# A change to a kernel

A Trainium2 kernel in raw Bass. Each change is traced through the code before it is run; then its result is given, and at the end why.

## The inputs

From the reference program:

~~~python
kernel_name = 'mk_adaln_attn_ffn_d1_seqx_r4_2ea6de'
~~~

The reference program's inputs, by name, type and shape:

~~~text
x: float32 [8, 256, 1024]
itok_B_0_23: int32 [8]
itok_B_3_7: int32 [8]
L0_cond_W: float32 [1024, 1024]
L0_cond_b: float32 [1024]
L0_cond_lora_As: float32 [32, 1024, 16]
L0_cond_lora_Bs: float32 [32, 16, 1024]
L0_attn_w_q: float32 [1024, 1024]
L0_attn_w_k: float32 [1024, 256]
L0_attn_w_v: float32 [1024, 256]
L0_attn_w_o: float32 [1024, 1024]
L0_cond2_weight: float32 [8, 1024, 1024]
L0_ffn_router_w: float32 [4, 1024]
L0_ffn_A: float32 [4, 16, 1024]
L0_ffn_B: float32 [4, 1024, 16]
~~~

## The kernel

This version passes the check below. Parts that the changes do not touch are left out, as marked.

~~~python
from contextlib import ExitStack
import numpy as np
import concourse.bass as bass
from concourse import mybir
P = 128
B, T, D = 8, 256, 1024
KT = D // P
H, G, HD = 32, 8, 32
HG = H // G
NKV = G * HD
NQKV = D + 2 * NKV
R = 16
LORA_SCALE = 2.0
E = 4
ER = E * R
EC = ER + E
FFN_SCALE = 4.0
T2 = 2 * T
PAIRS = B // 2
ATT_SCALE = float(HD) ** -0.5
F32 = mybir.dt.float32
F32R = mybir.dt.float32r
I32 = mybir.dt.int32
ACT = mybir.ActivationFunctionType
ALU = mybir.AluOpType
AX = mybir.AxisListType
BLOCKS = ["k0", "q0", "q1", "q2", "v0", "v1", "q3", "k1", "q4", "q5", "q6", "q7"]
NB = len(BLOCKS)
CHUNKS = 3
CB = NB // CHUNKS
# ... lines 31 to 33 left out
def f(ap):
    return ap.bitcast(F32)
BASE = 16512
WQ = BASE
SMALL = WQ + NB * 2 * D * 4
R0 = SMALL + 1024
R1 = R0 + 32768
R2 = R1 + 22528
class Stage:
    pass
def placer(nc):
    def at(name, shape, dt, offset):
        return nc.alloc_sbuf_tensor_at(name, shape, dt, offset=offset)
    return at
def fold_stage(nc, sem, at, ctx, wq, id_sb, idx_sb, ones, W, Wqkv, bias, lora_BT, ident, idx, idx2_sb, idx2,
# ... lines 49 to 60 left out
    psF = ctx.enter_context(nc.psum_tensor("psF", [P, 8, 512], F32))
# ... lines 62 to 76 left out
    def by_batch(ap):
        return ap.rearrange("p k b r -> p b k r")
    def bank(j, m):
        return (m + 2 * j) % 8
    def sync(sp, ahead):
        def load_q(j, k):
            sp.dma_start(q_raw[:, k], Wqkv[k * P:(k + 1) * P, j * 512:(j + 1) * 512]).then_inc(q_landed[k], 16)
        for k in range(KT):
            load_q(0, k)
            sp.dma_start(w_raw[:, k], W[k * P:(k + 1) * P]).then_inc(w_landed[k], 16)
            if k == 0:
                sp.dma_start(idx_sb[:], idx).then_inc(idx_landed, 16)
                sp.dma_start(idx2_sb[:], idx2).then_inc(idx_landed, 16)
            if k == 1:
                sp.dma_start(id_sb[:], ident).then_inc(id_landed, 16)
                sp.dma_start(bias_sb[:], bias).then_inc(bias_landed, 16)
        for j in range(CHUNKS):
            if j + 1 < CHUNKS:
                sp.wait_ge(acc_done, 2 * KT * (j + 1))
                for k in range(KT):
                    sp.wait_ge(b_used, KT * j + k + 1)
                    load_q(j + 1, k)
            else:
                ahead(sp)
            cols = slice(j * 512, (j + 1) * 512)
            sp.wait_ge(bp_done, j + 1)
            for part in range(2):
                sp.dma_start(b_scratch[part, :, cols], f(bp[:, part])).then_inc(bp_stored, 16)
            sp.wait_ge(brow_done, j + 1)
            sp.dma_start(bb_scratch[:, cols], f(brow[:])).then_inc(brow_stored, 16)
    def gpsimd(pool):
        pool.memset(ones[:], 1.0).then_inc(ones_set, 1)
        pool.wait_ge(idx_landed, 32)
        for b in range(B):
            slot = pool.value_load(idx_sb[0:1, b:b + 1], min_val=0, max_val=31)
            pool.dma_start(bt_raw[:, b], lora_BT[bass.ds(slot, 1)].rearrange("s p k r -> p (s k) r")
                           ).then_inc(bt_landed, 16)
    def scalar(act, ahead):
        def split_q(j, k):
            act.wait_ge(q_landed[k], 16 * (j + 1))
            nc.scalar.activation(q_hi[:, k], q_raw[:, k], ACT.Copy).then_inc(q_hi_done, 1)
        for k in range(KT):
            split_q(0, k)
            act.wait_ge(w_landed[k], 16)
            nc.scalar.activation(w_hi[:, k], w_raw[:, k], ACT.Copy).then_inc(w_hi_done, 1)
        act.wait_ge(bt_landed, 16 * B)
        nc.scalar.activation(by_batch(bt_hi[:]), bt_raw[:], ACT.Copy).then_inc(bt_hi_done, 1)
        for j in range(CHUNKS):
            if j == CHUNKS - 1:
                ahead(act, False)
            for m in range(KT):
                act.wait_ge(tile_done, KT * j + m + 1)
                nc.scalar.activation(wq[:, CB * j:CB * (j + 1), 0, m * P:(m + 1) * P],
                                     psF[:, bank(j, m)].rearrange("p (u c) -> p u c", u=CB),
                                     ACT.Copy).then_inc(tile_hi, 1)
            if j + 1 < CHUNKS:
                for k in range(KT):
                    split_q(j + 1, k)
            else:
                ahead(act, True)
            act.wait_ge(b_used, KT * (j + 1))
            if j:
                act.wait_ge(bp_stored, 32 * j)
            nc.scalar.activation(bp[:, 0], psF[:, bank(j, 0)], ACT.Copy).then_inc(bp_hi_done, 1)
            act.wait_ge(bias_done, j + 1)
            nc.scalar.activation(brow[:], psF[0:2, bank(j, 1)], ACT.Copy).then_inc(brow_hi_done, 1)
    def vector(dve, ahead):
        def split_q(j, k):
            dve.wait_ge(q_hi_done, KT * j + k + 1)
            dve.tensor_tensor(q_lo[:, k], q_raw[:, k], f(q_hi[:, k]), ALU.subtract).then_inc(q_lo_done, 1)
        def accumulate(j):
            if j:
                dve.wait_ge(brow_stored, 16 * j)
            else:
                dve.wait_ge(bias_landed, 16)
            for k in range(KT):
                dve.wait_ge(q_lo_done, KT * j + k + 1)
                for part, q in enumerate((q_hi, q_lo)):
                    n = 2 * (KT * j + k) + part
                    if k == 0 and part == 0:
                        dve.tensor_scalar(acc[:], f(q[:, k]), bias_sb[:, k:k + 1], None, ALU.mult).then_inc(acc_done, 1)
                    else:
                        dve.wait_ge(acc_done, n)
                        dve.scalar_tensor_tensor(acc[:], f(q[:, k]), bias_sb[:, k:k + 1], acc[:],
                                                 ALU.mult, ALU.add).then_inc(acc_done, 1)
        for k in range(KT):
            split_q(0, k)
            dve.wait_ge(w_hi_done, k + 1)
            dve.tensor_tensor(w_lo[:, k], w_raw[:, k], f(w_hi[:, k]), ALU.subtract).then_inc(w_lo_done, 1)
        dve.wait_ge(bt_hi_done, 1)
        dve.tensor_tensor(by_batch(bt_lo[:]), bt_raw[:], by_batch(f(bt_hi[:])), ALU.subtract).then_inc(bt_lo_done, 1)
        dve.wait_ge(id_landed, 16)
        for j in range(CHUNKS):
            accumulate(j)
            if j == CHUNKS - 1:
                ahead(dve, False)
            for m in range(KT):
                dve.wait_ge(tile_hi, KT * j + m + 1)
                units, cols = slice(CB * j, CB * (j + 1)), slice(m * P, (m + 1) * P)
                dve.tensor_tensor(wq[:, units, 1, cols], psF[:, bank(j, m)].rearrange("p (u c) -> p u c", u=CB),
                                  f(wq[:, units, 0, cols]), ALU.subtract).then_inc(tile_lo, 1)
            if j + 1 < CHUNKS:
                for k in range(KT):
                    split_q(j + 1, k)
            else:
                ahead(dve, True)
            dve.wait_ge(bp_hi_done, j + 1)
            dve.tensor_tensor(bp[:, 1], psF[:, bank(j, 0)], f(bp[:, 0]), ALU.subtract).then_inc(bp_done, 1)
            dve.wait_ge(brow_hi_done, j + 1)
            dve.scalar_tensor_tensor(brow[:], f(brow[:]), id_sb[0:2, 1:2], psF[0:2, bank(j, 1)],
                                     ALU.mult, ALU.subtract).then_inc(brow_done, 1)
    def tensor(pe):
        for j in range(CHUNKS):
            for k in range(KT):
                if j == 0:
                    pe.wait_ge(w_lo_done, k + 1)
                pe.wait_ge(q_lo_done, KT * j + k + 1)
                for m in range(KT):
                    if j and k == 0:
                        if m < 6:
                            pe.wait_ge(tile_lo, KT * (j - 1) + m + 3)
                        elif m == 6:
                            pe.wait_ge(bp_done, j)
                        else:
                            pe.wait_ge(brow_done, j)
                    for i, (w, q) in enumerate(((w_hi, q_hi), (w_hi, q_lo), (w_lo, q_hi))):
                        mm = pe.matmul(psF[:, bank(j, m)], w[:, k, m * P:(m + 1) * P], q[:, k],
                                       start=(k == 0 and i == 0), stop=(k == KT - 1 and i == 2))
                    if k == KT - 1:
                        mm.then_inc(tile_done, 1)
                if j == CHUNKS - 1 and k < KT - 1:
                    mm.then_inc(w_used, 1)
            if j == 0:
                pe.wait_ge(bt_lo_done, 1)
            pe.wait_ge(tile_lo, KT * j + 1)
            for k in range(KT):
                for i, (b, q) in enumerate(((bt_hi, q_hi), (bt_hi, q_lo), (bt_lo, q_hi))):
                    mm = pe.matmul(psF[:, bank(j, 0)], b[:, k].rearrange("p b r -> p (b r)"), q[:, k],
                                   start=(k == 0 and i == 0), stop=(k == KT - 1 and i == 2))
                mm.then_inc(b_used, 1)
            if j == 0:
                pe.wait_ge(ones_set, 1)
            pe.wait_ge(tile_lo, KT * j + 2)
            pe.wait_ge(acc_done, 2 * KT * (j + 1))
            pe.matmul(psF[0:2, bank(j, 1)], ones[:, 0:2], acc[:], start=True, stop=True).then_inc(bias_done, 1)
    st.sync, st.gpsimd, st.scalar, st.vector, st.tensor = sync, gpsimd, scalar, vector, tensor
    return st
WORK = [
    (["v0"], ["q1:0-4"]),
    (["q1:4-8"], ["v1"]),
    (["v2"], ["q2:0-4"]),
    (["q2:4-8"], ["v3"]),
    (["q3:0-4"], ["q3:4-6"]),
    (["q3:6-8", "k1:0-2"], ["k1:2-4"]),
    (["k1:4-8"], ["q4:0-2"]),
    (["q4:2-8"], ["q5:0-2"]),
    (["q5:2-5"], ["q5:5-6"]),
    (["q5:6-8", "q6:0-1"], ["q6:1-2"]),
    (["q6:2-5"], ["q6:5-6"]),
    (["q6:6-8", "q7:0-1"], ["q7:1-2"]),
    (["q7:2-5"], ["q7:5-6"]),
    (["q7:6-8"], []),
    (["+u", "+k0:0-5"], ["+k0:5-8", "+q0:0-1"]),
    (["+q0:1-8"], []),
]
SEQ = ["u", "k0", "q0", "v0", "q1", "v1", "v2", "q2", "v3", "q3", "k1", "q4", "q5", "q6", "q7"]
NS = len(SEQ)
SEQ_DVE = [u for u in SEQ if u[0] != "v"]
ND = len(SEQ_DVE)
STEPS = 2 * G
N = PAIRS * STEPS
def work(n, part):
    for w in WORK[n % STEPS][part] if n < N else []:
        p = n // STEPS + (w[0] == "+")
        u, _, ks = w.lstrip("+").partition(":")
        first, end = (int(v) for v in ks.split("-")) if ks else (0, KT)
        if p < PAIRS:
            yield p, u, first, end
def finished(n, part):
    return [(p, u) for p, u, _, end in work(n, part) if end == KT]
def unit(p, u):
    return NS * p + SEQ.index(u)
def dve_unit(p, u):
    return ND * p + SEQ_DVE.index(u)
def attend_stage(nc, sem, at, ctx, wq, id_sb, idx_sb, ones, nmax, nmax_parts, before, ahead, xT, lora_A, b_scratch,
                 bb_scratch, oT):
    KK = 2
    TILES = 4
    st = Stage()
    x = at("x_hl", [P, KT, 2, T2], F32R, R0)
    x_raw = at("x_raw", [P, 4, T2], F32, R1)
    a_stack = at("a_stack", [P, 2, KT, 4 * R], F32R, R1 + 8192)
    u_t = at("u_t", [32, T2], F32, R1 + 12288)
    a_raw = at("a_raw", [P, 2, KT, R], F32, R1 + 12288)
    u_stack = at("u_stack", [98, T2], F32R, R1 + 14336)
    b_stack = at("b_stack", [98, NQKV], F32R, R1 + 16384)
    k_stack = at("k_stack", [98, 2, G, T], F32R, R2)
    q_stack = at("q_stack", [98, 2, 2, HG, T], F32R, R2 + 16384)
    probs = at("probs", [P, 2, KK, HG * T], F32, R2 + 32768)
    v_sb = at("v_sb", [P, 2, KK, G, HD], F32, R2 + 49152)
    nmax_rows = at("nmax_rows", [16, 2, P], F32, R2 + 53248)
    o_sb = at("o_sb", [P, 2, T], F32, R2 + 54272)
    rden = at("rden", [P, T], F32, R2 + 56320)
    psP = ctx.enter_context(nc.psum_tensor("psP", [P, 2, 512], F32))
    psS = ctx.enter_context(nc.psum_tensor("psS", [P, 2, 512], F32))
    psT = ctx.enter_context(nc.psum_tensor("psT", [P, 2, 512], F32))
    psO = ctx.enter_context(nc.psum_tensor("psO", [P, 2, T], F32))
    psM = ctx.enter_context(nc.psum_tensor("psM", [P, 512], F32))
# ... lines 285 to 289 left out
    proj_done, proj_act, proj_dve = sem("proj_done"), sem("proj_act"), sem("proj_dve")
    half_hi = sem("half_hi")
    k_dup = [sem(f"k_dup{j}") for j in range(2)]
    q_dup = [sem(f"q_dup{j}") for j in range(2)]
    s_done, s_max = sem("s_done"), sem("s_max")
    nmax_hi, nmax_lo = sem("nmax_hi"), sem("nmax_lo")
    turned, rows_done, rows_landed = sem("turned"), sem("rows_done"), sem("rows_landed")
    st_done, exp_done = sem("st_done"), sem("exp_done")
    pv_done, rden_done, o_copied = sem("pv_done"), sem("rden_done"), sem("o_copied")
    o_stored = [sem(f"o_stored{i}") for i in range(2)]
    st.proj_done, st.proj_act, st.proj_dve, st.s_max = proj_done, proj_act, proj_dve, s_max
    st.exp_done, st.pv_done, st.o_copied, st.o_stored = exp_done, pv_done, o_copied, o_stored
    def both(ap):
        return ap.rearrange("p (b t) -> p b t", b=2)
    def where(n):
        s = n % STEPS
        return n // STEPS, s // 2, s % 2, (s // 2) % 2
    def bank(p, u):
        return unit(p, u) % 2
    def load_x(sp, p, k):
        sp.dma_start(both(x_raw[:, k % 4]), xT[2 * p:2 * p + 2, :, k].rearrange("b p t -> p b t")
                     ).then_inc(x_landed[k % 4], 16)
    def split_x_hi(act, p, k):
        act.wait_ge(x_landed[k % 4], 16 * (2 * p + k // 4 + 1))
        if p:
            act.wait_ge(x_used, KT * (p - 1) + k + 1)
        elif k < KT - 1:
            act.wait_ge(before.w_used, k + 1)
        else:
            act.wait_ge(before.tile_done, CHUNKS * KT)
        nc.scalar.activation(x[:, k, 0], x_raw[:, k % 4], ACT.Copy).then_inc(x_hi_done, 1)
    def split_x_lo(dve, p, k):
        dve.wait_ge(x_hi_done, KT * p + k + 1)
        dve.tensor_tensor(x[:, k, 1], x_raw[:, k % 4], f(x[:, k, 0]), ALU.subtract).then_inc(x_lo_done, 1)
    def split_a_hi(act, p):
        act.wait_ge(a_landed, 32 * (p + 1))
        if p == 0:
            act.wait_ge(filled, 1)
        for c in range(2):
            ins = nc.scalar.activation(a_stack[:, c, :, c * R:(c + 1) * R], a_raw[:, c], ACT.Copy)
        ins.then_inc(a_hi_done, 1)
    def split_a_lo(dve, p):
        dve.wait_ge(a_hi_done, p + 1)
        for c in range(2):
            ins = dve.tensor_tensor(a_stack[:, c, :, (2 + c) * R:(3 + c) * R], a_raw[:, c],
                                    f(a_stack[:, c, :, c * R:(c + 1) * R]), ALU.subtract)
        ins.then_inc(a_lo_done, 1)
# ... lines 337 to 342 left out
    def ahead_scalar(act, last):
        for k in [KT - 1] if last else range(KT - 1):
            split_x_hi(act, 0, k)
        if not last:
            split_a_hi(act, 0)
    def ahead_vector(dve, last):
        for k in [KT - 1] if last else range(KT - 1):
            split_x_lo(dve, 0, k)
        if not last:
            split_a_lo(dve, 0)
    def sync(sp):
        def load_b(p):
            if p:
                sp.wait_ge(proj_done, unit(p, "u"))
            for part, row in ((0, 0), (1, 32), (0, 64)):
                sp.dma_start(f(b_stack[row:row + 32]), b_scratch[part, 32 * p:32 * p + 32]).then_inc(b_landed, 16)
            sp.dma_start(f(b_stack[96:98]), bb_scratch).then_inc(b_landed, 16)
        def double(p, u):
            j = int(u[1:] or 0)
            if u[0] in "qk":
                sp.wait_ge(proj_act, unit(p, u) + 1)
            if u[0] == "q":
                sp.dma_start(f(q_stack[64:96, j % 2]), f(q_stack[0:32, j % 2])).then_inc(q_dup[j % 2], 16)
            elif u[0] == "k":
                sp.dma_start(f(k_stack[32:64, :, 4 * j:4 * j + 4]),
                             f(k_stack[0:32, :, 4 * j:4 * j + 4])).then_inc(k_dup[j], 16)
        def step(n):
            p, g, c, slot = where(n)
            s = n % STEPS
            for part in range(2):
                for unit_ in finished(n, part):
                    double(*unit_)
            if n < N:
                sp.wait_ge(rows_done, n + 1)
                for part in range(2):
                    sp.dma_start(f(q_stack[96 + part:97 + part, slot, c].rearrange("p h t -> p (h t)")),
                                 nmax_rows[8 * part:8 * part + 8, n % 2]).then_inc(rows_landed, 16)
            if n >= 2:
                po, go, co, _ = where(n - 2)
                sp.wait_ge(o_copied, n - 1)
                sp.dma_start(oT[2 * po + co, :, go], o_sb[:, n % 2]).then_inc(o_stored[n % 2], 16)
            if n < N and p + 1 < PAIRS:
                if s == 2:
                    for k in range(4):
                        sp.wait_ge(x_lo_done, KT * p + k + 5)
                        load_x(sp, p + 1, k)
                if s == 12:
                    for k in range(4, KT):
                        sp.wait_ge(x_lo_done, KT * (p + 1) + k - 3)
                        load_x(sp, p + 1, k)
                if s == 13:
                    load_b(p + 1)
            ahead.sync(sp, n)
        sp.wait_ge(before.bp_stored, 32 * CHUNKS)
        sp.wait_ge(before.brow_stored, 16 * CHUNKS)
        load_b(0)
        for u in ("k0", "q0"):
            double(0, u)
        for n in range(N + 2):
            step(n)
    def gpsimd(pool):
        def load_a(p):
            for c in range(2):
                slot = pool.value_load(idx_sb[0:1, 2 * p + c:2 * p + c + 1], min_val=0, max_val=31)
                pool.dma_start(a_raw[:, c], lora_A[bass.ds(slot, 1)].rearrange("s p k r -> p (s k) r")
                               ).then_inc(a_landed, 16)
        pool.wait_ge(before.w_used, 6)
        load_a(0)
        pool.memset(f(a_stack[:]), 0.0).then_inc(filled, 1)
        pool.wait_ge(filled, 1)
        pool.memset(f(u_stack[96:98]), -1.0).then_inc(filled, 1)
        pool.wait_ge(filled, 2)
        pool.wait_ge(before.bias_done, CHUNKS)
        pool.memset(f(k_stack[96:98]), 1.0).then_inc(filled, 1)
        for p in range(1, PAIRS):
            pool.wait_ge(u_lo_done, p)
            load_a(p)
        ahead.gpsimd(pool)
    def scalar(act):
        def copy_u(p):
            act.wait_ge(proj_done, unit(p, "u") + 1)
            nc.scalar.activation(u_t[:], psP[32:64, bank(p, "u")], ACT.Copy).then_inc(proj_act, 1)
            act.wait_ge(proj_dve, dve_unit(p, "u") + 1)
            nc.scalar.activation(u_stack[0:32], u_t[:], ACT.Copy, scale=LORA_SCALE).then_inc(u_hi_done, 1)
            act.wait_ge(u_hi_done, p + 1)
            nc.scalar.activation(u_stack[32:64], f(u_stack[0:32]), ACT.Copy).then_inc(u_dup_done, 1)
        def copy_heads(p, u, to):
            act.wait_ge(proj_done, unit(p, u) + 1)
            for h in range(HG):
                ins = nc.scalar.activation(to(h), both(psP[32 * h:32 * h + 32, bank(p, u)]), ACT.Copy)
                if h == 1:
                    ins.then_inc(half_hi, 1)
            ins.then_inc(proj_act, 1)
        def copy_k(p, j):
            if p:
                act.wait_ge(st_done, TILES * (STEPS * (p - 1) + 8 * (j + 1)))
            copy_heads(p, f"k{j}", lambda i: k_stack[0:32, :, 4 * j + i])
        def copy_q(p, g):
            read_by = STEPS * p + 2 * g - 3
            if read_by >= 0:
                act.wait_ge(st_done, TILES * (read_by + 1))
            copy_heads(p, f"q{g}", lambda h: q_stack[0:32, g % 2, :, h])
        def copy_v(p, t):
            c = t // 2
            act.wait_ge(proj_done, unit(p, f"v{t}") + 1)
            if p:
                act.wait_ge(pv_done, STEPS * p + c - 1)
            nc.scalar.activation(v_sb[:, c, t % 2], psP[:, bank(p, f"v{t}"), 0:NKV].rearrange("p (g d) -> p g d", g=G),
                                 ACT.Copy).then_inc(proj_act, 1)
        def evacuate(p, u):
            if u == "u":
                copy_u(p)
            else:
                {"k": copy_k, "q": copy_q, "v": copy_v}[u[0]](p, int(u[1]))
        def exp(n, i):
            act.wait_ge(st_done, TILES * n + i + 1)
            if i == 0 and n >= 2:
                act.wait_ge(pv_done, n - 1)
            nc.scalar.activation(probs[:, n % 2, i % 2, (i // 2) * 512:(i // 2 + 1) * 512], psT[:, i % 2],
                                 ACT.Exp, scale=ATT_SCALE).then_inc(exp_done, 1)
        def step(n):
            p, s = n // STEPS, n % STEPS
            for unit_ in finished(n, 0):
                if unit_[1] == "u":
                    evacuate(*unit_)
            if 1 <= n <= N:
                exp(n - 1, 0)
                exp(n - 1, 1)
            if s == 13 and p + 1 < PAIRS:
                for k in range(4, KT):
                    split_x_hi(act, p + 1, k)
            for unit_ in finished(n, 0):
                if unit_[1] != "u":
                    evacuate(*unit_)
            for unit_ in finished(n, 1):
                if unit_[1][0] == "v":
                    evacuate(*unit_)
            if 1 <= n <= N:
                exp(n - 1, 2)
                exp(n - 1, 3)
            if n < N:
                act.wait_ge(turned, n + 1)
                nc.scalar.activation(nmax_rows[:, n % 2], psM[0:16, 0:P], ACT.Copy).then_inc(rows_done, 1)
            for unit_ in finished(n, 1):
                if unit_[1][0] != "v":
                    evacuate(*unit_)
            if n < N and p + 1 < PAIRS:
                if s == 8:
                    split_a_hi(act, p + 1)
                if s == 12:
                    for k in range(4):
                        split_x_hi(act, p + 1, k)
            ahead.scalar(act, n)
        act.wait_ge(filled, 3)
        for u in ("u", "k0", "q0"):
            evacuate(0, u)
        for n in range(N + 2):
            step(n)
    def vector(dve):
        def lows(p, u, to, hi):
            for h in range(HG):
                if h == 0:
                    dve.wait_ge(half_hi, 10 * p + [v for v in SEQ if v[0] in "qk"].index(u) + 1)
                if h == 2:
                    dve.wait_ge(proj_act, unit(p, u) + 1)
                ins = dve.tensor_tensor(to(h), both(psP[32 * h:32 * h + 32, bank(p, u)]), f(hi(h)), ALU.subtract)
            ins.then_inc(proj_dve, 1)
        def evacuate(p, u):
            j = int(u[1:] or 0)
            if u == "u":
                dve.wait_ge(proj_act, unit(p, "u") + 1)
                dve.tensor_tensor(u_t[:], psP[0:32, bank(p, "u")], u_t[:], ALU.add).then_inc(proj_dve, 1)
                dve.wait_ge(u_hi_done, p + 1)
                dve.scalar_tensor_tensor(u_stack[64:96], u_t[:], LORA_SCALE, f(u_stack[0:32]),
                                         ALU.mult, ALU.subtract).then_inc(u_lo_done, 1)
            elif u[0] == "k":
                lows(p, u, lambda i: k_stack[64:96, :, 4 * j + i], lambda i: k_stack[0:32, :, 4 * j + i])
            elif u[0] == "q":
                lows(p, u, lambda h: q_stack[32:64, j % 2, :, h], lambda h: q_stack[0:32, j % 2, :, h])
        def maxima(n, i):
            hp, qt = i // 2, i % 2
            dve.wait_ge(s_done, TILES * n + i + 1)
            dve.tensor_reduce(nmax[:, n % 2, 2 * hp:2 * hp + 2, qt], psS[:, i % 2].rearrange("p (h k) -> p h k", h=2),
                              AX.X, ALU.max, negate=True).then_inc(s_max, 1)
        def split_maxima(n):
            flat = nmax[:, n % 2].rearrange("p h q -> p (h q)")
            dve.wait_ge(s_max, TILES * (n + 1))
            dve.tensor_copy(nmax_parts[:, n % 2, 0:8], flat).then_inc(nmax_hi, 1)
            dve.wait_ge(nmax_hi, n + 1)
            dve.tensor_tensor(nmax_parts[:, n % 2, 8:16], flat, f(nmax_parts[:, n % 2, 0:8]),
                              ALU.subtract).then_inc(nmax_lo, 1)
        def normalise(n):
            dve.wait_ge(pv_done, n + 1)
            dve.reciprocal(rden[:], psO[:, 1]).then_inc(rden_done, 1)
            if n >= 2:
                dve.wait_ge(o_stored[n % 2], 16 * (n // 2))
            dve.wait_ge(rden_done, n + 1)
            dve.tensor_tensor(o_sb[:, n % 2], psO[:, 0], rden[:], ALU.mult).then_inc(o_copied, 1)
        def step(n):
            p, s = n // STEPS, n % STEPS
            if n < N:
                maxima(n, 0)
                maxima(n, 1)
            for unit_ in finished(n, 0):
                if unit_[1] == "u":
                    evacuate(*unit_)
            if n < N:
                maxima(n, 2)
                maxima(n, 3)
                split_maxima(n)
            if s == 13 and p + 1 < PAIRS:
                for k in range(4, KT):
                    split_x_lo(dve, p + 1, k)
            for unit_ in finished(n, 0):
                if unit_[1] != "u":
                    evacuate(*unit_)
            if n >= 2:
                normalise(n - 2)
            for unit_ in finished(n, 1):
                evacuate(*unit_)
            if n < N and p + 1 < PAIRS:
                if s == 8:
                    split_a_lo(dve, p + 1)
                if s == 12:
                    for k in range(4):
                        split_x_lo(dve, p + 1, k)
            ahead.vector(dve, n)
        dve.wait_ge(filled, 3)
        for u in ("u", "k0", "q0"):
            evacuate(0, u)
        for n in range(N + 2):
            step(n)
    def tensor(pe):
        def free(p, u):
            i = unit(p, u) - 2
            if i >= 0:
                pe.wait_ge(proj_act, i + 1)
                q, v = i // NS, SEQ[i % NS]
                if v in SEQ_DVE:
                    pe.wait_ge(proj_dve, dve_unit(q, v) + 1)
            else:
                pe.wait_ge(before.tile_lo, CHUNKS * KT)
        def project_u(p):
            free(p, "u")
            pe.wait_ge(a_lo_done, p + 1)
            out = psP[0:64, bank(p, "u")]
            for c in range(2):
                cols = slice(c * T, (c + 1) * T)
                for k in range(KT):
                    if c == 0:
                        pe.wait_ge(x_lo_done, KT * p + k + 1)
                    if k == 0:
                        pe.matmul(out[:, cols], a_stack[:, c, k], x[:, k, 0, cols], start=True, stop=False)
                    pe.matmul(out[0:32, cols], a_stack[:, c, k, 0:32], x[:, k, 1, cols], start=False, stop=False,
                              skip_group_check=True)
                    if k:
                        mm = pe.matmul(out[:, cols], a_stack[:, c, k], x[:, k, 0, cols], start=False,
                                       stop=(k == KT - 1))
            mm.then_inc(proj_done, 1)
        def low_rank_ready(p):
            pe.wait_ge(b_landed, 64 * (p + 1))
            pe.wait_ge(u_dup_done, p + 1)
            pe.wait_ge(u_lo_done, p + 1)
        def project(p, u, first, end):
            if first == 0:
                free(p, u)
            i = BLOCKS.index(u)
            out = psP[:, bank(p, u)]
            for k in range(first, end):
                for n_, (w, part) in enumerate(((0, 0), (0, 1), (1, 0))):
                    mm = pe.matmul(out, wq[:, i, w, k * P:(k + 1) * P], x[:, k, part],
                                   start=(k == 0 and n_ == 0), stop=False)
                if u == "q7":
                    mm.then_inc(x_used, 1)
            if end == KT:
                if u == "k0":
                    low_rank_ready(p)
                pe.matmul(out, b_stack[:, i * P:(i + 1) * P], u_stack[:], start=False, stop=True).then_inc(proj_done, 1)
        def project_v(p, t):
# ... lines 622 to 628 left out
            pe.matmul(out, u_stack[:, toks], b_stack[:, i * P:(i + 2) * P], start=False, stop=True).then_inc(proj_done, 1)
        def run_work(n, part):
            for p, u, first, end in work(n, part):
                if u == "u":
                    project_u(p)
                elif u[0] == "v":
                    project_v(p, int(u[1]))
                else:
                    project(p, u, first, end)
        def scores(n, i):
            p, g, c, slot = where(n)
            hp, qt = i // 2, i % 2
            if i == 0:
                if n == 0:
                    pe.wait_ge(filled, 3)
                pe.wait_ge(proj_dve, dve_unit(p, f"q{g}") + 1)
                pe.wait_ge(q_dup[slot], 16 * (4 * p + g // 2 + 1))
                if g % 4 == 0:
                    pe.wait_ge(k_dup[g // 4], 16 * (p + 1))
            if n or i >= 2:
                pe.wait_ge(s_max, TILES * n + i - 1)
            for j in range(2):
                mm = pe.matmul(psS[:, i % 2, j * T:(j + 1) * T], q_stack[0:96, slot, c, 2 * hp + j, qt * P:(qt + 1) * P],
                               k_stack[0:96, c, g], start=True, stop=True)
            mm.then_inc(s_done, 1)
        def scores_t(n, i):
            p, g, c, slot = where(n)
            hp, kt = i // 2, i % 2
            if i == 0:
                pe.wait_ge(rows_landed, 32 * (n + 1))
            if n or i >= 2:
                pe.wait_ge(exp_done, TILES * n + i - 1)
            pe.matmul(psT[:, kt], k_stack[0:98, c, g, kt * P:(kt + 1) * P],
                      q_stack[0:98, slot, c, 2 * hp:2 * hp + 2].rearrange("p h t -> p (h t)"),
                      start=True, stop=True).then_inc(st_done, 1)
        def outputs(n):
            p, g, c, _ = where(n)
            pe.wait_ge(exp_done, TILES * (n + 1))
            if n:
                pe.wait_ge(o_copied, n)
            if g == 0:
                pe.wait_ge(proj_act, unit(p, f"v{2 * c + 1}") + 1)
            for half in range(2):
                for kt in range(KK):
                    for h in range(HG):
                        mm = pe.matmul(psO[HD * h:HD * h + HD, half], ones[:] if half else v_sb[:, c, kt, g],
                                       probs[:, n % 2, kt, h * T:(h + 1) * T], start=(kt == 0), stop=(kt == KK - 1))
            mm.then_inc(pv_done, 1)
        def turn(n):
            pe.wait_ge(nmax_lo, n + 1)
            pe.transpose(psM[0:16, 0:P], f(nmax_parts[:, n % 2]), id_sb[:]).then_inc(turned, 1)
        def step(n):
            for part in range(2):
                if n < N:
                    scores(n, 2 * part)
                    scores(n, 2 * part + 1)
                run_work(n, part)
                if 1 <= n <= N:
                    scores_t(n - 1, 2 * part)
                    scores_t(n - 1, 2 * part + 1)
            if n >= 2:
                outputs(n - 2)
            if n < N:
                turn(n)
        project_u(0)
        project(0, "k0", 0, KT)
        project(0, "q0", 0, KT)
        for n in range(N + 2):
            step(n)
    st.ahead_sync, st.ahead_scalar, st.ahead_vector = ahead_sync, ahead_scalar, ahead_vector
    st.sync, st.gpsimd, st.scalar, st.vector, st.tensor = sync, gpsimd, scalar, vector, tensor
    return st
def finish_stage(nc, sem, at, ctx, wq, id_sb, idx_sb, before, ahead, xT, oT, Wo, cond2, RA, ffn_B, outT):
    RAW, SPLIT = 4, 2
    ROWS_AT = [[0], [1], [2], [3], [4], [5], [6, 7], []]
    YT = KT // 2
    CH = 16
# ... lines 706 to 723 left out
    psW = ctx.enter_context(nc.psum_tensor("psW", [P, 2, 512], F32))
    psG = ctx.enter_context(nc.psum_tensor("psG", [P, 2, 512], F32))
    psY = ctx.enter_context(nc.psum_tensor("psY", [P, 2, 512], F32))
    psX = ctx.enter_context(nc.psum_tensor("psX", [P, 2, 512], F32))
# ... lines 728 to 745 left out
    stored = sem("stored")
    def o_part(c, part):
        return wq[:, 8 + 2 * c + part].rearrange("p w (k t) -> p (w k) t", t=T)
    def o_land(c):
        return o_raw[:, c, 1]
    def load_o(sp, n):
        if n >= 2:
            sp.wait_ge(wo_done, KT * (n - 1))
        sp.dma_start(o_land(n % 2), oT[n]).then_inc(o_landed, 16)
    def ahead_sync(sp, n):
        if n == N - 3:
            sp.wait_ge(before.proj_done, PAIRS * NS)
            for k in range(KT):
                sp.dma_start(wo_raw[:, k, 1], Wo[k * P:(k + 1) * P]).then_inc(wo_landed[k], 16)
            sp.dma_start(ra_raw[:], RA).then_inc(const_landed, 16)
            for i in range(2):
                sp.wait_ge(before.o_stored[i], 16 * G)
            load_o(sp, 0)
    def load_x(sp, n):
        sp.dma_start(x_sb[:, n % 2], xT[n]).then_inc(x_landed[n % 2], 16)
    def sync(sp):
        def store(n):
            sp.wait_ge(y_added, YT * (n + 1))
            sp.dma_start(outT[n], x_sb[:, n % 2]).then_inc(stored, 16)
        sp.wait_ge(before.pv_done, N)
        sp.wait_ge(before.o_copied, N)
        load_x(sp, 0)
        load_x(sp, 1)
        for half in range(2):
            sp.dma_start(fb_raw[ER * half:ER * (half + 1)], ffn_B).then_inc(fb_landed, 16)
        for s in before.o_stored:
            sp.wait_ge(s, 16 * N // 2)
        for n in range(B):
            if n + 1 < B:
                load_o(sp, n + 1)
            if n:
                store(n - 1)
                if n + 1 < B:
                    sp.wait_ge(stored, 16 * n)
                    load_x(sp, n + 1)
        store(B - 1)
        sp.wait_ge(stored, 16 * B)
    def gpsimd(pool):
        for n in range(B):
            slot = pool.value_load(idx_sb[0:1, n:n + 1], min_val=0, max_val=7)
            for k in range(KT):
                if n == 0 and k == 0:
                    pool.wait_ge(before.proj_done, PAIRS * NS)
                if KT * n + k >= RAW:
                    pool.wait_ge(cond_lo_done, KT * n + k - RAW + 1)
                pool.dma_start(cond_raw[:, k % RAW], cond2[bass.ds(slot, 1), k].rearrange("s p d -> (s p) d")
                               ).then_inc(cond_landed[k % RAW], 16)
    def scale_hi(act, n):
        act.wait_ge(o_landed, 16 * (n + 1))
        nc.scalar.activation(o_part(n % 2, 0), o_land(n % 2), ACT.Copy).then_inc(o_hi_done, 1)
    def scale_lo(dve, n):
        dve.wait_ge(o_hi_done, n + 1)
        dve.tensor_tensor(o_part(n % 2, 1), o_land(n % 2), f(o_part(n % 2, 0)), ALU.subtract).then_inc(o_lo_done, 1)
    def ahead_scalar(act, n):
        if n >= N - 2:
            for k in (2 * (n - N + 2), 2 * (n - N + 2) + 1):
                act.wait_ge(wo_landed[k], 16)
                nc.scalar.activation(wq[:, k, 0], wo_raw[:, k, 1], ACT.Copy).then_inc(wo_hi_done, 1)
        if n == N + 1:
            scale_hi(act, 0)
    def ahead_vector(dve, n):
        if n >= N - 2:
            for k in (2 * (n - N + 2), 2 * (n - N + 2) + 1):
                dve.wait_ge(wo_hi_done, k + 1)
                dve.tensor_tensor(wq[:, k, 1], wo_raw[:, k, 1], f(wq[:, k, 0]), ALU.subtract).then_inc(wo_lo_done, 1)
        if n == N + 1:
            scale_lo(dve, 0)
    def ahead_gpsimd(pool):
        pass
    def scalar(act):
        def cond_row(r):
            act.wait_ge(cond_landed[r % RAW], 16 * (r // RAW + 1))
            if r >= SPLIT:
                act.wait_ge(cond_used, r - SPLIT + 1)
            nc.scalar.activation(cond_hi[:, r % SPLIT], cond_raw[:, r % RAW], ACT.Copy).then_inc(cond_hi_done, 1)
        def gates(n):
            act.wait_ge(shifted, n)
            nc.scalar.activation(gate[:], beats[:], ACT.Exp).then_inc(gate_exp, 1)
        def gated_part(n):
            act.wait_ge(gated_turned, n)
            nc.scalar.activation(gated_hi[:], psX[:, 1, 0:T], ACT.Copy, scale=FFN_SCALE).then_inc(gated_hi_done, 1)
        def batch(n):
            if n == 0:
                nc.scalar.activation(ra_hi[:], ra_raw[:], ACT.Copy).then_inc(ra_hi_done, 1)
                cond_row(0)
                cond_row(1)
            else:
                gates(n)
            cond_row(KT * n + 2)
            cond_row(KT * n + 3)
            if n:
                gated_part(n)
            for k in (4, 5, 6, 7):
                cond_row(KT * n + k)
            if n + 1 < B:
                scale_hi(act, n + 1)
            if n == 0:
                act.wait_ge(fb_landed, 32)
                nc.scalar.activation(fb_stack[:], fb_raw[:], ACT.Copy).then_inc(fb_hi_done, 1)
            act.wait_ge(cond_used, KT * (n + 1))
            nc.scalar.activation(g_sb[:], psG[0:EC].rearrange("p a b -> p (a b)"), ACT.Copy).then_inc(g_copied, 1)
            if n + 1 < B:
                cond_row(KT * (n + 1))
                cond_row(KT * (n + 1) + 1)
        act.wait_ge(const_landed, 16)
        act.wait_ge(before.pv_done, N)
        act.wait_ge(before.o_copied, N)
        for n in range(B):
            batch(n)
        gates(B)
        gated_part(B)
# ... lines 862 to 874 left out
            def step(ins):
                done[0] += 1
                ins.then_inc(chain, 1)
                dve.wait_ge(chain, CH * (n - 1) + done[0] + 1)
# ... lines 879 to 1046 left out
_INS = ["xT", "itok_A", "itok_C", "W", "bias", "lora_A", "lora_BT", "Wqkv", "Wo", "cond2", "RA", "ffn_B", "ident"]
def build(nc, a, outT):
    oT = nc.dram_tensor("o_scratch", (B, P, G, T), F32).ap()
    b_scratch = nc.dram_tensor("b_scratch", (2, P, NQKV), F32).ap()
    bb_scratch = nc.dram_tensor("bb_scratch", (2, NQKV), F32).ap()
    with ExitStack() as outer:
        def sem(name):
            return outer.enter_context(nc.semaphore(name))
        at = placer(nc)
# ... lines 1056 to 1097 left out
def kernel(x, itok_B_0_23, itok_B_3_7, L0_cond_W, L0_cond_b, L0_cond_lora_As, L0_cond_lora_Bs, L0_attn_w_q,
# ... lines 1099 to 1123 left out
    for name in _INS:
        v = np.ascontiguousarray(arrays[name])
        sent[f"in_{name}"] = v
        aps[name] = nc.dram_tensor(f"in_{name}", v.shape, mybir.dt.from_np(v.dtype), kind="ExternalInput").ap()
    outT = nc.dram_tensor("outT", (B, P, KT, T), F32, kind="ExternalOutput").ap()
# ... lines 1129 to 1133 left out
~~~

## The check

Each version is built for the chip and then run in the instruction-level simulator with its race detector on. The run must end, and the outputs must be finite and agree with the reference within bounds. A version can fail by a data race, a semaphore race, a deadlock, NaN or inf, wrong values, a read of memory that it has not written, or a refusal by the build. The simulator fills memory that was never written with NaN and refuses most reads of bytes that still belong to an earlier tile. The race detector takes semaphore waits and drains, with what follows from them, as order. Queue order serves between TensorE's matmuls and transposes, except in the row-tile case below; on another engine it does not order a compute instruction's write after an earlier compute instruction's read, whatever the distance. It also counts as data races, when nothing orders them, two engines on one PSUM bank and 32-partition quadrant, reads included; two matmuls from different row tiles of one tiling mode into one bank and quadrant; and two Pool instructions in which different Q7 cores both read or both write the same 16 partitions, the cores being counted from each operand's start partition. A wait on an engine's compute instruction covers its earlier compute instructions. Most reads of SBUF or PSUM bytes last written under another tensor's name are refused, padding included.

## Change 1, to the kernel above

~~~diff
--- before.py
+++ after.py
@@ -222,24 +222,24 @@
     st.sync, st.gpsimd, st.scalar, st.vector, st.tensor = sync, gpsimd, scalar, vector, tensor
     return st
 WORK = [
-    (["v0"], ["q1:0-4"]),
-    (["q1:4-8"], ["v1"]),
-    (["v2"], ["q2:0-4"]),
-    (["q2:4-8"], ["v3"]),
-    (["q3:0-4"], ["q3:4-6"]),
-    (["q3:6-8", "k1:0-2"], ["k1:2-4"]),
-    (["k1:4-8"], ["q4:0-2"]),
-    (["q4:2-8"], ["q5:0-2"]),
-    (["q5:2-5"], ["q5:5-6"]),
-    (["q5:6-8", "q6:0-1"], ["q6:1-2"]),
-    (["q6:2-5"], ["q6:5-6"]),
-    (["q6:6-8", "q7:0-1"], ["q7:1-2"]),
-    (["q7:2-5"], ["q7:5-6"]),
+    (["q2:0-3"], ["q2:3-6"]),
+    (["v0"], ["q2:6-8"]),
+    (["v1"], ["v2"]),
+    (["v3"], ["q3:0-3"]),
+    (["q3:3-6"], ["q3:6-8", "k1:0-2"]),
+    (["k1:2-5"], ["k1:5-8"]),
+    (["q4:0-4"], ["q4:4-8"]),
+    (["q5:0-3"], ["q5:3-5"]),
+    (["q5:5-8"], ["q6:0-2"]),
+    (["q6:2-4"], ["q6:4-6"]),
+    (["q6:6-8", "q7:0-1"], ["q7:1-3"]),
+    (["q7:3-5"], ["q7:5-6"]),
     (["q7:6-8"], []),
-    (["+u", "+k0:0-5"], ["+k0:5-8", "+q0:0-1"]),
-    (["+q0:1-8"], []),
+    (["+u", "+k0:0-3"], ["+k0:3-7"]),
+    (["+k0:7-8", "+q0:0-3"], ["+q0:3-8"]),
+    (["+q1:0-4"], ["+q1:4-8"]),
 ]
-SEQ = ["u", "k0", "q0", "v0", "q1", "v1", "v2", "q2", "v3", "q3", "k1", "q4", "q5", "q6", "q7"]
+SEQ = ["u", "k0", "q0", "q1", "v0", "q2", "v1", "v2", "v3", "q3", "k1", "q4", "q5", "q6", "q7"]
 NS = len(SEQ)
 SEQ_DVE = [u for u in SEQ if u[0] != "v"]
 ND = len(SEQ_DVE)
@@ -262,6 +262,7 @@
                  bb_scratch, oT):
     KK = 2
     TILES = 4
+    QS = 3
     st = Stage()
     x = at("x_hl", [P, KT, 2, T2], F32R, R0)
     x_raw = at("x_raw", [P, 4, T2], F32, R1)
@@ -271,8 +272,8 @@
     u_stack = at("u_stack", [98, T2], F32R, R1 + 14336)
     b_stack = at("b_stack", [98, NQKV], F32R, R1 + 16384)
     k_stack = at("k_stack", [98, 2, G, T], F32R, R2)
-    q_stack = at("q_stack", [98, 2, 2, HG, T], F32R, R2 + 16384)
-    probs = at("probs", [P, 2, KK, HG * T], F32, R2 + 32768)
+    q_stack = at("q_stack", [98, QS, 2, HG, T], F32R, R2 + 16384)
+    probs = at("probs", [P, KK, HG * T], F32, R2 + 40960)
     v_sb = at("v_sb", [P, 2, KK, G, HD], F32, R2 + 49152)
     nmax_rows = at("nmax_rows", [16, 2, P], F32, R2 + 53248)
     o_sb = at("o_sb", [P, 2, T], F32, R2 + 54272)
@@ -290,7 +291,7 @@
     proj_done, proj_act, proj_dve = sem("proj_done"), sem("proj_act"), sem("proj_dve")
     half_hi = sem("half_hi")
     k_dup = [sem(f"k_dup{j}") for j in range(2)]
-    q_dup = [sem(f"q_dup{j}") for j in range(2)]
+    q_dup = [sem(f"q_dup{j}") for j in range(QS)]
     s_done, s_max = sem("s_done"), sem("s_max")
     nmax_hi, nmax_lo = sem("nmax_hi"), sem("nmax_lo")
     turned, rows_done, rows_landed = sem("turned"), sem("rows_done"), sem("rows_landed")
@@ -303,7 +304,7 @@
         return ap.rearrange("p (b t) -> p b t", b=2)
     def where(n):
         s = n % STEPS
-        return n // STEPS, s // 2, s % 2, (s // 2) % 2
+        return n // STEPS, s // 2, s % 2, (n // 2) % QS
     def bank(p, u):
         return unit(p, u) % 2
     def load_x(sp, p, k):
@@ -362,43 +363,45 @@
             if u[0] in "qk":
                 sp.wait_ge(proj_act, unit(p, u) + 1)
             if u[0] == "q":
-                sp.dma_start(f(q_stack[64:96, j % 2]), f(q_stack[0:32, j % 2])).then_inc(q_dup[j % 2], 16)
+                slot = (G * p + j) % QS
+                sp.dma_start(f(q_stack[64:96, slot]), f(q_stack[0:32, slot])).then_inc(q_dup[slot], 16)
             elif u[0] == "k":
                 sp.dma_start(f(k_stack[32:64, :, 4 * j:4 * j + 4]),
                              f(k_stack[0:32, :, 4 * j:4 * j + 4])).then_inc(k_dup[j], 16)
         def step(n):
-            p, g, c, slot = where(n)
-            s = n % STEPS
-            for part in range(2):
-                for unit_ in finished(n, part):
-                    double(*unit_)
-            if n < N:
-                sp.wait_ge(rows_done, n + 1)
+            p, s = n // STEPS, n % STEPS
+            for unit_ in finished(n, 0):
+                double(*unit_)
+            if 1 <= n <= N:
+                _, _, c, slot = where(n - 1)
+                sp.wait_ge(rows_done, n)
                 for part in range(2):
                     sp.dma_start(f(q_stack[96 + part:97 + part, slot, c].rearrange("p h t -> p (h t)")),
-                                 nmax_rows[8 * part:8 * part + 8, n % 2]).then_inc(rows_landed, 16)
-            if n >= 2:
-                po, go, co, _ = where(n - 2)
-                sp.wait_ge(o_copied, n - 1)
-                sp.dma_start(oT[2 * po + co, :, go], o_sb[:, n % 2]).then_inc(o_stored[n % 2], 16)
+                                 nmax_rows[8 * part:8 * part + 8, (n - 1) % 2]).then_inc(rows_landed, 16)
+            if n >= 3:
+                po, go, co, _ = where(n - 3)
+                sp.wait_ge(o_copied, n - 2)
+                sp.dma_start(oT[2 * po + co, :, go], o_sb[:, (n - 3) % 2]).then_inc(o_stored[(n - 3) % 2], 16)
+            for unit_ in finished(n, 1):
+                double(*unit_)
             if n < N and p + 1 < PAIRS:
                 if s == 2:
                     for k in range(4):
                         sp.wait_ge(x_lo_done, KT * p + k + 5)
                         load_x(sp, p + 1, k)
-                if s == 12:
+                if s == 11:
                     for k in range(4, KT):
                         sp.wait_ge(x_lo_done, KT * (p + 1) + k - 3)
                         load_x(sp, p + 1, k)
-                if s == 13:
+                if s == 12:
                     load_b(p + 1)
             ahead.sync(sp, n)
         sp.wait_ge(before.bp_stored, 32 * CHUNKS)
         sp.wait_ge(before.brow_stored, 16 * CHUNKS)
         load_b(0)
-        for u in ("k0", "q0"):
+        for u in ("k0", "q0", "q1"):
             double(0, u)
-        for n in range(N + 2):
+        for n in range(N + 3):
             step(n)
     def gpsimd(pool):
         def load_a(p):
@@ -438,10 +441,10 @@
                 act.wait_ge(st_done, TILES * (STEPS * (p - 1) + 8 * (j + 1)))
             copy_heads(p, f"k{j}", lambda i: k_stack[0:32, :, 4 * j + i])
         def copy_q(p, g):
-            read_by = STEPS * p + 2 * g - 3
+            slot, read_by = (G * p + g) % QS, 2 * (G * p + g - QS) + 1
             if read_by >= 0:
                 act.wait_ge(st_done, TILES * (read_by + 1))
-            copy_heads(p, f"q{g}", lambda h: q_stack[0:32, g % 2, :, h])
+            copy_heads(p, f"q{g}", lambda h: q_stack[0:32, slot, :, h])
         def copy_v(p, t):
             c = t // 2
             act.wait_ge(proj_done, unit(p, f"v{t}") + 1)
@@ -456,9 +459,9 @@
                 {"k": copy_k, "q": copy_q, "v": copy_v}[u[0]](p, int(u[1]))
         def exp(n, i):
             act.wait_ge(st_done, TILES * n + i + 1)
-            if i == 0 and n >= 2:
-                act.wait_ge(pv_done, n - 1)
-            nc.scalar.activation(probs[:, n % 2, i % 2, (i // 2) * 512:(i // 2 + 1) * 512], psT[:, i % 2],
+            if i == 0 and n:
+                act.wait_ge(pv_done, n)
+            nc.scalar.activation(probs[:, i % 2, (i // 2) * 512:(i // 2 + 1) * 512], psT[:, i % 2],
                                  ACT.Exp, scale=ATT_SCALE).then_inc(exp_done, 1)
         def step(n):
             p, s = n // STEPS, n % STEPS
@@ -466,9 +469,12 @@
                 if unit_[1] == "u":
                     evacuate(*unit_)
             if 1 <= n <= N:
-                exp(n - 1, 0)
-                exp(n - 1, 1)
-            if s == 13 and p + 1 < PAIRS:
+                act.wait_ge(turned, n)
+                nc.scalar.activation(nmax_rows[:, (n - 1) % 2], psM[0:16, 0:P], ACT.Copy).then_inc(rows_done, 1)
+            if 2 <= n <= N + 1:
+                exp(n - 2, 0)
+                exp(n - 2, 1)
+            if n < N and s == 12 and p + 1 < PAIRS:
                 for k in range(4, KT):
                     split_x_hi(act, p + 1, k)
             for unit_ in finished(n, 0):
@@ -477,26 +483,23 @@
             for unit_ in finished(n, 1):
                 if unit_[1][0] == "v":
                     evacuate(*unit_)
-            if 1 <= n <= N:
-                exp(n - 1, 2)
-                exp(n - 1, 3)
-            if n < N:
-                act.wait_ge(turned, n + 1)
-                nc.scalar.activation(nmax_rows[:, n % 2], psM[0:16, 0:P], ACT.Copy).then_inc(rows_done, 1)
+            if 2 <= n <= N + 1:
+                exp(n - 2, 2)
+                exp(n - 2, 3)
             for unit_ in finished(n, 1):
                 if unit_[1][0] != "v":
                     evacuate(*unit_)
             if n < N and p + 1 < PAIRS:
                 if s == 8:
                     split_a_hi(act, p + 1)
-                if s == 12:
+                if s == 11:
                     for k in range(4):
                         split_x_hi(act, p + 1, k)
             ahead.scalar(act, n)
         act.wait_ge(filled, 3)
-        for u in ("u", "k0", "q0"):
+        for u in ("u", "k0", "q0", "q1"):
             evacuate(0, u)
-        for n in range(N + 2):
+        for n in range(N + 3):
             step(n)
     def vector(dve):
         def lows(p, u, to, hi):
@@ -518,7 +521,8 @@
             elif u[0] == "k":
                 lows(p, u, lambda i: k_stack[64:96, :, 4 * j + i], lambda i: k_stack[0:32, :, 4 * j + i])
             elif u[0] == "q":
-                lows(p, u, lambda h: q_stack[32:64, j % 2, :, h], lambda h: q_stack[0:32, j % 2, :, h])
+                slot = (G * p + j) % QS
+                lows(p, u, lambda h: q_stack[32:64, slot, :, h], lambda h: q_stack[0:32, slot, :, h])
         def maxima(n, i):
             hp, qt = i // 2, i % 2
             dve.wait_ge(s_done, TILES * n + i + 1)
@@ -550,27 +554,27 @@
                 maxima(n, 2)
                 maxima(n, 3)
                 split_maxima(n)
-            if s == 13 and p + 1 < PAIRS:
+            if n < N and s == 12 and p + 1 < PAIRS:
                 for k in range(4, KT):
                     split_x_lo(dve, p + 1, k)
             for unit_ in finished(n, 0):
                 if unit_[1] != "u":
                     evacuate(*unit_)
-            if n >= 2:
-                normalise(n - 2)
+            if n >= 3:
+                normalise(n - 3)
             for unit_ in finished(n, 1):
                 evacuate(*unit_)
             if n < N and p + 1 < PAIRS:
                 if s == 8:
                     split_a_lo(dve, p + 1)
-                if s == 12:
+                if s == 11:
                     for k in range(4):
                         split_x_lo(dve, p + 1, k)
             ahead.vector(dve, n)
         dve.wait_ge(filled, 3)
-        for u in ("u", "k0", "q0"):
+        for u in ("u", "k0", "q0", "q1"):
             evacuate(0, u)
-        for n in range(N + 2):
+        for n in range(N + 3):
             step(n)
     def tensor(pe):
         def free(p, u):
@@ -642,7 +646,7 @@
                 if n == 0:
                     pe.wait_ge(filled, 3)
                 pe.wait_ge(proj_dve, dve_unit(p, f"q{g}") + 1)
-                pe.wait_ge(q_dup[slot], 16 * (4 * p + g // 2 + 1))
+                pe.wait_ge(q_dup[slot], 16 * ((G * p + g) // QS + 1))
                 if g % 4 == 0:
                     pe.wait_ge(k_dup[g // 4], 16 * (p + 1))
             if n or i >= 2:
@@ -672,28 +676,35 @@
                 for kt in range(KK):
                     for h in range(HG):
                         mm = pe.matmul(psO[HD * h:HD * h + HD, half], ones[:] if half else v_sb[:, c, kt, g],
-                                       probs[:, n % 2, kt, h * T:(h + 1) * T], start=(kt == 0), stop=(kt == KK - 1))
+                                       probs[:, kt, h * T:(h + 1) * T], start=(kt == 0), stop=(kt == KK - 1))
             mm.then_inc(pv_done, 1)
         def turn(n):
             pe.wait_ge(nmax_lo, n + 1)
             pe.transpose(psM[0:16, 0:P], f(nmax_parts[:, n % 2]), id_sb[:]).then_inc(turned, 1)
         def step(n):
-            for part in range(2):
-                if n < N:
-                    scores(n, 2 * part)
-                    scores(n, 2 * part + 1)
-                run_work(n, part)
-                if 1 <= n <= N:
-                    scores_t(n - 1, 2 * part)
-                    scores_t(n - 1, 2 * part + 1)
-            if n >= 2:
-                outputs(n - 2)
             if n < N:
-                turn(n)
+                scores(n, 0)
+                scores(n, 1)
+            run_work(n, 0)
+            if n >= 3:
+                outputs(n - 3)
+            if 1 <= n <= N:
+                turn(n - 1)
+            if 2 <= n <= N + 1:
+                scores_t(n - 2, 0)
+                scores_t(n - 2, 1)
+            if n < N:
+                scores(n, 2)
+                scores(n, 3)
+            run_work(n, 1)
+            if 2 <= n <= N + 1:
+                scores_t(n - 2, 2)
+                scores_t(n - 2, 3)
         project_u(0)
         project(0, "k0", 0, KT)
         project(0, "q0", 0, KT)
-        for n in range(N + 2):
+        project(0, "q1", 0, KT)
+        for n in range(N + 3):
             step(n)
     st.ahead_sync, st.ahead_scalar, st.ahead_vector = ahead_sync, ahead_scalar, ahead_vector
     st.sync, st.gpsimd, st.scalar, st.vector, st.tensor = sync, gpsimd, scalar, vector, tensor
@@ -802,14 +813,14 @@
         dve.wait_ge(o_hi_done, n + 1)
         dve.tensor_tensor(o_part(n % 2, 1), o_land(n % 2), f(o_part(n % 2, 0)), ALU.subtract).then_inc(o_lo_done, 1)
     def ahead_scalar(act, n):
-        if n >= N - 2:
+        if N - 2 <= n < N + 2:
             for k in (2 * (n - N + 2), 2 * (n - N + 2) + 1):
                 act.wait_ge(wo_landed[k], 16)
                 nc.scalar.activation(wq[:, k, 0], wo_raw[:, k, 1], ACT.Copy).then_inc(wo_hi_done, 1)
         if n == N + 1:
             scale_hi(act, 0)
     def ahead_vector(dve, n):
-        if n >= N - 2:
+        if N - 2 <= n < N + 2:
             for k in (2 * (n - N + 2), 2 * (n - N + 2) + 1):
                 dve.wait_ge(wo_hi_done, k + 1)
                 dve.tensor_tensor(wq[:, k, 1], wo_raw[:, k, 1], f(wq[:, k, 0]), ALU.subtract).then_inc(wo_lo_done, 1)
~~~

### Trace

1. Hunks in order.
- WORK/SEQ: new schedule; q1 joins the prologue; SEQ becomes u, k0, q0, q1, v0, q2, v1, ... This sets `unit`, `dve_unit`, the psP bank `unit % 2`, and the counts on proj_done, proj_act, proj_dve, half_hi.
- `QS = 3`; q_stack gets three slots; probs loses its slot and moves to R2+40960; q_dup has three semaphores; `where` gives slot `(n // 2) % QS`.
- sync: `double` uses slot `(G*p+j) % QS`; the rows DMA serves n-1, the store n-3; x loads at s=11, `load_b` at s=12; N+3 steps.
- scalar: `copy_q` slot and read_by; `exp` waits `pv_done` n; the rows copy serves n-1, exp n-2; x splits at s=11, 12.
- vector: slot in `lows`; `normalise(n - 3)`; splits at s=11, 12.
- tensor: q_dup count; probs index; step reordered.
- finish: ahead ranges bounded by N+2.

2. Space. q_stack is 3×2×4×256×4 = 24576 bytes, R2+16384 to R2+40960. probs is 2×1024×4 = 8192, ending at R2+49152, where v_sb starts. No overlap.

3. Does TensorE issue the units in SEQ order? The counts assume so: `act.wait_ge(proj_done, unit(p, u) + 1)`. SEQ indices for p=0: u0, k0 1, q0 2, q1 3, v0 4, q2 5, v1 6. The prologue finishes u, k0, q0, q1, so proj_done reaches 4. Then:
- step 0 part 0: `q2:0-3`, with `free(0,"q2")`: i=3, waits proj_act 4 and proj_dve for q1, both met by the prologue evacuations. Bank 5%2 = 1.
- step 0 part 1: `q2:3-6`.
- step 1 part 0: `v0`, unit 4, bank 0; its last matmul brings proj_done to 5.
- step 1 part 1: `q2:6-8` finishes, proj_done 6 = unit+1.
q2 starts before v0 but finishes after it, so the finish order is SEQ order, and they use different banks. The `free` call of project_v is left out and is not guessed at. Next come v1 (6, bank 0), v2 (7), v3 (8), q3 (9), k1, q4 to q7, then +u, +k0, +q0, +q1, each finishing in SEQ order. Across pairs NS=15: q2 of p=1 is unit 20 and frees unit 18 = q1(1), evacuated at step 15 part 1. That closes.

4. x reuse. `split_x_hi(act, p+1, k)` waits `x_used` KT*p+k+1. At ACT step 11's end, k=0..3 need q7:0-3 done; TensorE runs q7:0-1 and 1-3 in step 10 and 3-5 in step 11 part 0, without needing ACT's step 11 end. At ACT step 12, k=4..7 need q7 up to 8, run in step 12 part 0. `+u` at step 13 waits x_lo_done, which DVE gives at s=12. SP at s=11 waits x_lo_done 8(p+1)+k-3, given at DVE step 11's end. TensorE step 12 `turn(11)` and `scores_t(10)` need rows_landed of n=10, issued at SP step 11 before that wait. No cycle here.

5. `load_b(p+1)` at s=12 waits `proj_done` unit(p+1,"u") = 15(p+1), meaning q7 finished, which happens in step 12 part 0. project_v's b_stack reads are earlier on TensorE. k0 of p+1 waits b_landed at step 14. Closed by that wait.

6. u_stack and k_stack. `+u` is evacuated at step 13, after proj_done for u covers q7's read of u_stack. `copy_k(p+1, 0)` waits st_done 4×(16p+8), long met. `copy_k(p, 1)` at step 5 part 1 waits the whole previous pair's st_done, reached at TensorE step 1 of this pair. k1 is first needed by `scores(8)`. k0(p+1) finishes at step 14; it overwrites groups 0-3 only.

7. q slots. Global group Q = 8p+g uses slot Q%3, matching `(n//2) % 3` since n//2 = Q. `copy_q` waits st_done 4×(2(Q-3)+2): all scores_t of n = 2(Q-3)+1, issued at TensorE step 2Q-3 part 1. Finish steps: q3 at step 4 needs step 3; q4 at 6 needs 5; q5 at step 8 part 0 needs 7; q6 at 10 needs 9; q7 at 12 needs 11; +q0 (Q=8) at 14 needs 13; +q1 (Q=9) finishes at step 15 part 1 and needs step 15 part 1, whose scores_t follow `run_work` and need exp_done of exp(13,0..1), which ACT issues earlier in step 15. Met. q2 of p=1 (Q=10) finishes at step 17 part 1 and needs step 17; same pattern. Readiness: `scores(2Q)` for q3 at step 6, q4 (finished 6) at 8, q5 at 10, q7 at 14; all finish earlier. q_dup count 16×(Q//3+1) matches one DMA per slot use.

8. The rows DMA writes q_stack[96:98, slot, c] for n-1, last read by scores_t(n-7). It waits rows_done n, after `turned` n; turn(n-1) follows scores_t(n-7) on TensorE. Ordered.

9. psM. `turn(n-1)` at TensorE step n writes psM and waits only `nmax_lo` n. The earlier reader is ACT's copy for n-2, at ACT step n-1, which increments rows_done n-1. Is that copy ordered before turn(n-1)? TensorE waits before it in step n: `outputs(n-3)` waits exp_done 4(n-2), that is exp(n-3,3), issued at ACT step n-1 after the rows copy. This holds for n≥3. For n=2 there is no `outputs`. turn(1) against the copy at ACT step 1: in TensorE step 1, scores_t is skipped (2 <= n). In step 2, `scores(2,0)` waits proj_dve for q1 and q_dup, both prologue events. `run_work(2,0)` is v1, unit 6; a `free` would wait proj_act 5, v0's evacuation, which ACT issues at step 1 after the rows copy. That call lies in the omitted part of project_v; bank reuse in psP needs such a wait. `nmax_lo` 2 comes from DVE step 1, whose prior waits involve no ACT step 1 instruction. This edge rests on the unseen lines.

10. nmax_rows slot (n-1)%2: written at ACT step n, last read by the SP DMA for n-3. ACT step n-1 ran exp(n-3), waiting st_done after scores_t(n-3), which waited rows_landed 32(n-2). Ordered.

11. rows_landed is one semaphore. scores_t(m,0) waits 32(m+1) at step m+2, after turn(m+1) was issued in the same step. Rows DMAs for m+1 wait rows_done m+2, which needs only `turned` m+2, from turn(m+1), issued before the wait. So SP can issue the DMAs for m+1 while those for m are unconfirmed. For m=0: SP step 1 issues two DMAs (target 32); TensorE step 2 runs turn(1); ACT copies; SP step 2 issues two more; nothing has yet observed rows_landed 32. TensorE's wait for 32 can be met by a mix of both pairs. The Trainium skill, DMA: Bandwidth & Descriptors, states that with two DMAs in flight on one semaphore the later one's increments can fill the earlier count. In the old code turn(n) followed scores_t(n-1), which closed this; the new order removes it. For later m, ACT's copy for m+1 comes before exp(m), so the wait on rows_done does not close it there either.

12. probs: exp(n,0) waits pv_done n; outputs(n) waits exp_done 4(n+1); outputs(n-3) precedes scores_t(n-2). No cycle. o_sb index (n-3)%2 matches `normalise`. The ahead bounds keep k within 0..7.

13. Weighing. The psM edge at n=2 is only possible and depends on omitted lines. The rows_landed wait is ambiguous at m=0 on every schedule: the increments for m=1 have no order with the wait for 32. The forecast is a semaphore race on rows_landed at scores_t(0,0).

Verdict before the run: it fails with a semaphore race (chance of passing: 10 in 100).

### Result

The version failed with a semaphore race.

~~~text
SemaphoreRace: SP (I-209) increments semaphore 170:rows_landed from 32 to 48 and is not ordered after PE (I-6331)'s wait for it >= 32, which can be met by SP (I-204) (incremented it to 16), SP (I-205) (incremented it to 32) and also by SP (I-205) (incremented it to 32) and this update: on hardware the wait may pass after either.
~~~

## Trying a fix

Step 11 of the trace: in the message, I-204 and I-205 are the row DMAs for block 0, I-209 is the first for block 1, and I-6331 is the wait of `scores_t(0, 0)`. Adjacent blocks need separate counts. Splitting `rows_landed` by parity avoids stalling SP and keeps the new order.

~~~diff
--- before.py
+++ after.py
@@ -295,5 +295,6 @@
     s_done, s_max = sem("s_done"), sem("s_max")
     nmax_hi, nmax_lo = sem("nmax_hi"), sem("nmax_lo")
-    turned, rows_done, rows_landed = sem("turned"), sem("rows_done"), sem("rows_landed")
+    turned, rows_done = sem("turned"), sem("rows_done")
+    rows_landed = [sem(f"rows_landed{i}") for i in range(2)]
     st_done, exp_done = sem("st_done"), sem("exp_done")
     pv_done, rden_done, o_copied = sem("pv_done"), sem("rden_done"), sem("o_copied")
@@ -378,5 +379,5 @@
                 for part in range(2):
                     sp.dma_start(f(q_stack[96 + part:97 + part, slot, c].rearrange("p h t -> p (h t)")),
-                                 nmax_rows[8 * part:8 * part + 8, (n - 1) % 2]).then_inc(rows_landed, 16)
+                                 nmax_rows[8 * part:8 * part + 8, (n - 1) % 2]).then_inc(rows_landed[(n - 1) % 2], 16)
             if n >= 3:
                 po, go, co, _ = where(n - 3)
@@ -660,5 +661,5 @@
             hp, kt = i // 2, i % 2
             if i == 0:
-                pe.wait_ge(rows_landed, 32 * (n + 1))
+                pe.wait_ge(rows_landed[n % 2], 32 * (n // 2 + 1))
             if n or i >= 2:
                 pe.wait_ge(exp_done, TILES * n + i - 1)
~~~

Block m+2 is the next to use block m's semaphore. Its DMAs follow `turn(m + 2)` at TensorE step m+3, after the wait of `scores_t(m, 0)` at step m+2, so they are ordered. Each block adds 32, so the count is 32 * (m // 2 + 1). One more semaphore is used and no memory. The remaining risks are the `psM` edge at step 2, which likely rests on `free` in the left-out lines of `project_v`, and unseen finish addresses. Chance of passing: 85 in 100.

The patched version passed the check.

The run confirms that the patched version passes; it was not run on a chip. The patch cures the fault and gives up no overlap: it adds a semaphore, and no new wait. "Adjacent blocks need separate counts" is too strong, because an SP wait on the earlier count before the next row DMAs would also order them, at the price of that overlap. The forecast guessed at `free` in the left-out lines of `project_v`; the run does not show those lines.

## Why change 1 failed

An increment that a wait did not count is safe when it is ordered after the wait or after the increments that the wait counted; here it was ordered after neither. In the original kernel `turn(n)` followed the `scores_t(n - 1, …)` calls, which protected the same wait.

A chip can be harmed (not run). `scores_t` could start on an early count and read stale `q_stack[96:98]` rows.

The trace in hindsight. The forecast was right. Step 11 decided it, with the right cause and the first case, m=0 and target 32, as in the message.

Step 4 has two false clauses. One is "k=0..3 need q7:0-3 done": in the notation of `WORK` the end is exclusive, and k=3 waits for `x_used` at 8p+4, so q7:0-4 must be done. The piece `q7:3-5` in step 11 part 0, which the step names, covers it. The other is "`turn(11)` and `scores_t(10)` need rows_landed of n=10". `turn(11)` waits only on `nmax_lo` 12; `scores_t(10, 0)` alone waits on rows_landed, at 352 in the failing version. The no-cycle finding stands.

Step 10's "Ordered" does not hold in the failing version. Its path runs through the wait of `scores_t` on rows_landed, which step 11 shows can be met by the next block's increments, so it does not prove that the row DMAs have read `nmax_rows`. With the counts split by parity, that path holds.

Step 9 left the psM edge, `turn(1)` against ScalarE's copy in step 1, to the left-out part of `project_v`. The patch does not touch that edge. The patched version has it and the race detector accepts it, likely through a `free` call in those lines.

To carry over. When a pipeline is deepened or one engine's steps are reordered, take each DMA semaphore shared by successive steps and check that the next step's increments are still ordered after the consumer's wait for the current count, or after the increments which that wait counts. If they are ordered after neither, give each in-flight slot its own semaphore, or make the issuing engine wait for the earlier count first.
